# Rebalancing the gathered-row rings (12 and 8 slots to 10 and 10), with the early weight chunks, late weight loads and bias row moved to match

A Trainium2 kernel in raw Bass, reviewed for correctness before it was run.

## The reference

~~~python
import numpy as np
import jax
import jax.numpy as jnp
def _softmax(x, axis=-1):
    return jax.nn.softmax(x, axis=axis)
def _gelu(x):
    return jax.nn.gelu(x, approximate=True)
def _silu(x):
    return jax.nn.silu(x)
def _sigmoid(x):
    return jax.nn.sigmoid(x)
def _layernorm(x, axis=-1, eps=1e-05):
    m = jnp.mean(x, axis=axis, keepdims=True)
    v = jnp.var(x, axis=axis, keepdims=True)
    return (x - m) / jnp.sqrt(v + eps)
def _scatter_add(tgt, idx, src, axis=0):
    return tgt.at[idx].add(src)
def _segment_sum(src, seg, n):
    return jax.ops.segment_sum(src, seg, n)
kernel_name = 'mk_gnn_preln_d2_gnn_r64_27f813'
def setup_inputs(seed: int=0):
    np.random.seed(seed)
    _w = jnp.asarray
    def _rec_inputs():
        import jax
        import jax.numpy as jnp
        _gk = jax.random.key(seed)
        x = -0.0003929 + 0.9999 * jax.random.normal(jax.random.fold_in(_gk, 1), (256, 1024), jnp.float32)
        _s = jax.random.randint(jax.random.fold_in(_gk, 2), (4096,), 0, 256, jnp.int32)
        _d = jax.random.randint(jax.random.fold_in(_gk, 3), (4096,), 0, 256, jnp.int32)
        _loop = jnp.arange(256, dtype=jnp.int32)
        src = jnp.concatenate([_s, _d, _loop])
        dst = jnp.concatenate([_d, _s, _loop])
        _o = jnp.argsort(dst, stable=True)
        src = src[_o]
        dst = dst[_o]
        edge_weight = -0.000130211 + 0.031236 * jax.random.normal(jax.random.fold_in(_gk, 13), (8448,), jnp.float32)
        return (x, src, dst, edge_weight)
    x, src, dst, edge_weight = _rec_inputs()
    def _L0_gnn_setup():
        import jax, jax.numpy as jnp
        import numpy as np
        NH, NO = (64, 192)
        N = NH + NO
        E_HH, E_OO, E_HO = (128, 640, 256)
        E = E_HH + E_OO + E_HO
        D = 1024
        key = jax.random.key(seed)
        ks = jax.random.split(key, 12)
        w = lambda k, s: jax.random.normal(k, s, jnp.float32) * 0.02
        return {'n_f': jax.random.normal(ks[0], (N, D), jnp.float32), 'W_hh': w(ks[1], (2 * D, D)), 'b_hh': jnp.zeros((D,), jnp.float32), 'W_oo': w(ks[2], (2 * D, D)), 'b_oo': jnp.zeros((D,), jnp.float32), 'W_ho': w(ks[3], (2 * D, D)), 'b_ho': jnp.zeros((D,), jnp.float32), 'W_a': w(ks[4], (D, 1)), 'b_a': jnp.zeros((1,), jnp.float32), 'W_hn': w(ks[5], (2 * D, D)), 'b_hn': jnp.zeros((D,), jnp.float32), 'W_on': w(ks[6], (2 * D, D)), 'b_on': jnp.zeros((D,), jnp.float32), 'edge_src': jax.random.randint(ks[7], (E,), 0, N, jnp.int32), 'edge_dst': jax.random.randint(ks[8], (E,), 0, N, jnp.int32)}
    _L0_gnn_all = _L0_gnn_setup()
    _L0_gnn_in = {k: v for k, v in _L0_gnn_all.items() if k in ('W_hh', 'b_hh', 'W_oo', 'b_oo', 'W_ho', 'b_ho', 'W_a', 'b_a', 'W_hn', 'b_hn', 'W_on', 'b_on')}
    del _L0_gnn_all
    def _L1_gnn_setup():
        import jax, jax.numpy as jnp
        import numpy as np
        INDIM = 1024
        OUTDIM = 1024
        NNZ = 1024
        N = 50000
        key = jax.random.key(seed)
        k1, k2, k3, k4, k5 = jax.random.split(key, 5)
        x = jax.random.normal(k1, (N, INDIM), dtype=jnp.float32)
        stdv = np.sqrt(6.0 / (INDIM + OUTDIM))
        nnz_weight = jax.random.uniform(k2, (NNZ,), dtype=jnp.float32, minval=-stdv, maxval=stdv)
        bias = jax.random.normal(k3, (OUTDIM,), dtype=jnp.float32) * 0.02
        row = jax.random.randint(k4, (NNZ,), 0, OUTDIM, dtype=jnp.int64)
        col = jax.random.randint(k5, (NNZ,), 0, INDIM, dtype=jnp.int64)
        edge_index = jnp.stack([row, col])
        return {'x': x, 'nnz_weight': nnz_weight, 'bias': bias, 'edge_index': edge_index}
    _L1_gnn_all = _L1_gnn_setup()
    _L1_gnn_in = {k: v for k, v in _L1_gnn_all.items() if k in ('bias',)}
    del _L1_gnn_all
    return {'x': x, 'src': src, 'dst': dst, 'edge_weight': edge_weight, 'L0_gnn_W_hh': _L0_gnn_in['W_hh'], 'L0_gnn_b_hh': _L0_gnn_in['b_hh'], 'L0_gnn_W_oo': _L0_gnn_in['W_oo'], 'L0_gnn_b_oo': _L0_gnn_in['b_oo'], 'L0_gnn_W_ho': _L0_gnn_in['W_ho'], 'L0_gnn_b_ho': _L0_gnn_in['b_ho'], 'L0_gnn_W_a': _L0_gnn_in['W_a'], 'L0_gnn_b_a': _L0_gnn_in['b_a'], 'L0_gnn_W_hn': _L0_gnn_in['W_hn'], 'L0_gnn_b_hn': _L0_gnn_in['b_hn'], 'L0_gnn_W_on': _L0_gnn_in['W_on'], 'L0_gnn_b_on': _L0_gnn_in['b_on'], 'L1_gnn_bias': _L1_gnn_in['bias']}
def reference(x, src, dst, edge_weight, L0_gnn_W_hh, L0_gnn_b_hh, L0_gnn_W_oo, L0_gnn_b_oo, L0_gnn_W_ho, L0_gnn_b_ho, L0_gnn_W_a, L0_gnn_b_a, L0_gnn_W_hn, L0_gnn_b_hn, L0_gnn_W_on, L0_gnn_b_on, L1_gnn_bias):
    import jax
    import jax.numpy as jnp
    def _L0_gnn_ref(n_f, W_hh, b_hh, W_oo, b_oo, W_ho, b_ho, W_a, b_a, W_hn, b_hn, W_on, b_on, edge_src, edge_dst):
        import jax, jax.numpy as jnp
        import numpy as np
        NH, NO = (64, 192)
        N = NH + NO
        E_HH, E_OO, E_HO = (128, 640, 256)
        E = E_HH + E_OO + E_HO
        D = 1024
        feat = jnp.concatenate([n_f[edge_src], n_f[edge_dst]], axis=1)
        e_hh = jax.nn.relu(feat[:E_HH] @ W_hh + b_hh)
        e_oo = jax.nn.relu(feat[E_HH:E_HH + E_OO] @ W_oo + b_oo)
        e_ho = jax.nn.relu(feat[E_HH + E_OO:] @ W_ho + b_ho)
        e_f = jnp.concatenate([e_hh, e_oo, e_ho], axis=0)
        logit = (e_f @ W_a + b_a)[:, 0]
        m = jax.lax.stop_gradient(jax.ops.segment_max(logit, edge_dst, num_segments=N))
        ex = jnp.exp(logit - m[edge_dst])
        den = jax.ops.segment_sum(ex, edge_dst, num_segments=N)
        alpha = ex / den[edge_dst]
        z_f = jax.ops.segment_sum(alpha[:, None] * n_f[edge_src], edge_dst, num_segments=N)
        nf2 = jnp.concatenate([n_f, z_f], axis=1)
        h_new = jax.nn.relu(nf2[:NH] @ W_hn + b_hn)
        o_new = jax.nn.relu(nf2[NH:] @ W_on + b_on)
        return jnp.concatenate([h_new, o_new], axis=0)
    def _L1_gnn_ref(x, nnz_weight, bias, edge_index):
        import jax, jax.numpy as jnp
        import numpy as np
        INDIM = 1024
        OUTDIM = 1024
        NNZ = 1024
        N = 50000
        row, col = (edge_index[0], edge_index[1])
        W = jnp.zeros((OUTDIM, INDIM), dtype=nnz_weight.dtype).at[row, col].add(nnz_weight)
        return x @ W.T + bias
    edge_index = jnp.stack([src, dst])
    h = jnp.maximum(_layernorm(x, axis=-1), 0.0)
    x = x + _L0_gnn_ref(h, L0_gnn_W_hh, L0_gnn_b_hh, L0_gnn_W_oo, L0_gnn_b_oo, L0_gnn_W_ho, L0_gnn_b_ho, L0_gnn_W_a, L0_gnn_b_a, L0_gnn_W_hn, L0_gnn_b_hn, L0_gnn_W_on, L0_gnn_b_on, src, dst)
    h = jnp.maximum(_layernorm(x, axis=-1), 0.0)
    x = x + _L1_gnn_ref(h, edge_weight, L1_gnn_bias, edge_index)
    return x
_drawn_inputs = setup_inputs
def setup_inputs(seed=0):
    import zlib
    import numpy as np
    out = dict(_drawn_inputs(seed))
    spreads = {'L0_gnn_b_hh': (0.0, 2.0),
     'L0_gnn_b_oo': (0.0, 2.0),
     'L0_gnn_b_ho': (0.0, 0.8),
     'L0_gnn_b_hn': (0.0, 0.1),
     'L0_gnn_b_on': (0.0, 0.1)}
    factors = {'L0_gnn_W_hh': 21.838,
     'L0_gnn_W_oo': 8.0,
     'L0_gnn_W_ho': 8.0,
     'L0_gnn_W_a': 8.0,
     'L1_gnn_bias': 2.968}
    for name, (base, spread) in spreads.items():
        noise = np.random.default_rng([zlib.crc32(name.encode()), seed]).standard_normal(out[name].shape)
        drawn = base * np.exp(spread * noise) if base else spread * noise
        out[name] = jnp.asarray(drawn.astype(out[name].dtype))
    for name, factor in factors.items():
        out[name] = (out[name] * factor).astype(out[name].dtype)
    return out
~~~

## The kernel before

This version passed the check below.

Parts that the change does not touch are left out, as marked.

~~~python
import concourse.bass as bass
from concourse import mybir
from contextlib import ExitStack
P = 128
N = 256
NT = N // P
D = 1024
KC = D // P
HALF = 512
E = 8448
ET = E // P
NH = 64
OO_TILES = 5
BEFORE_OO = 48
HO = list(range(1 + OO_TILES, ET))
OO = list(range(1, 1 + OO_TILES))
LOT = 3
HH_LOT = 6
def lots():
    end = len(HO) - LOT
    parts = [HO[i:i + LOT] for i in range(0, BEFORE_OO, LOT)] + [OO[:LOT], OO[LOT:]]
    parts += [HO[i:i + LOT] for i in range(BEFORE_OO, end, LOT)] + [HO[end:end + 2], HO[end + 2:]]
    parts.insert(HH_LOT, [0])
    return parts
LOTS = lots()
NLOTS = len(LOTS)
EARLY = list(range(1 + OO_TILES))
ENTRY = [len(EARLY) + sum(map(len, LOTS[:g])) for g in range(NLOTS + 1)]
COUNTED = EARLY + [t for lot in LOTS for t in lot if t > OO_TILES]
NTH = {t: i for i, t in enumerate(COUNTED)}
LTH = {t: i for i, t in enumerate(t for lot in LOTS for t in lot)}
LAST_OO = [OO[-1] in lot for lot in LOTS].index(True)
GATHERED = [t for lot in LOTS for t in lot if t != 0]
PLACE = {t: i for i, t in enumerate(GATHERED)}
WSLOTS = 5
HALVES = 4
NP = 12
NQ = 8
RING = 9
WRING = 6
LRING = 6
SPLIT = 2 * KC
HH = 2 * KC
PLAIN = 3 * KC
JOBS = 4 * KC
PRE_HEAD = 5
PRE = PRE_HEAD + 4
TOPS = SPLIT + HH - PRE + PLAIN
CHUNKS = TOPS + 2 * KC
PACE = [2, 1, 2, 1, 2] * 3 + [1, 1, 2, 2, 1]
JOBS_FROM = 3
JOBS_IN = [0] * JOBS_FROM + PACE + [0] * (NLOTS - JOBS_FROM - len(PACE))
LATE_TOP, LAST_TOP = 5, 6
FREED = len(GATHERED) - NP
LAST_SLOT = [(FREED + n) % NP for n in range(2 * (KC - LAST_TOP))]
ROWS_AT = FREED + len(LAST_SLOT)
ROW_SLOT = ROWS_AT % NP
HN_AT = ROWS_AT + NT
HN_IN_GP = 4
HN_SLOT = [(HN_AT + k) % NP for k in range(HN_IN_GP)]
BREP_AT = HN_AT + HN_IN_GP
BREP_SLOT = BREP_AT % NP
BIASES = 5
LOW0 = 32
NEG = -3.0e38
EPS = 1e-5
TAIL = (0, 1)
FREED_Q = len(GATHERED) - NQ
LATE_TILES, LAST_TILES, HN_TILES = 56, 61, 62
assert BREP_AT < len(GATHERED)
assert FREED_Q % NQ + 3 <= NQ
assert ROW_SLOT + NT <= NP
def uses_before(q):
    gone = q - WSLOTS
    if gone < SPLIT:
        return gone + 1
    return gone + PRE + 1 if gone < TOPS else TOPS + PRE + (gone - TOPS) // 2 + 1
def gnn_block(nc, x, edge_ids, edge_w, weights, bias_rows, w_a, b_a, l1_bias, out):
    f32, f32r, bf16, i32 = mybir.dt.float32, mybir.dt.float32r, mybir.dt.bfloat16, mybir.dt.int32
    ALU = mybir.AluOpType
    ACT = mybir.ActivationFunctionType
    AX = mybir.AxisListType
    h_rows = nc.dram_tensor("h_rows", (N, D), f32, kind="Internal").ap()
    p_ho = nc.dram_tensor("p_ho", (N, D), f32, kind="Internal").ap()
    q_ho = nc.dram_tensor("q_ho", (N, D), f32, kind="Internal").ap()
    p_oo = nc.dram_tensor("p_oo", (N, D), f32, kind="Internal").ap()
    q_oo = nc.dram_tensor("q_oo", (N, D), f32, kind="Internal").ap()
    by_tile = lambda t: t.rearrange("(a p) d -> p a d", p=P)
    ctx = ExitStack()
    with ctx:
        sb = lambda name, shape, dt: ctx.enter_context(nc.sbuf_tensor(name, shape, dt))
        pb = lambda name, shape, dt: ctx.enter_context(nc.psum_tensor(name, shape, dt))
        sem = lambda name: ctx.enter_context(nc.semaphore(name))
        def shared(*makes):
            with ExitStack() as part:
                return [part.enter_context(nc.sbuf_tensor(*m)) for m in makes]
# ... lines 97 to 99 left out
        T = sb("T", [P, 3, NT, D], f32)
        W = sb("W", [P, WSLOTS, D], f32)
        hT = sb("hT", [P, KC, N], f32)
        Wh, Wl, hTh, hTl = shared(("Wh", [P, HALVES, D], f32r), ("Wl", [P, HALVES, D], f32r),
                                  ("hTh", [P, KC, N], f32r), ("hTl", [P, KC, N], f32r))
        _, inv, off, Z, Ex, zT = shared(("gq_low", [P, FREED_Q % NQ, D], f32), ("inv", [P, NT, N], f32),
                                           ("off", [P, NT, N], f32), ("Z", [P, NT, N], f32), ("Ex", [P, NT, N], f32),
                                           ("zT", [P, KC, NH], f32))
        Gq = sb("Gq", [P, NQ, D], f32)
        RW = sb("RW", [P, WRING, 2, N], f32r)
        _, pre_l = shared(("rl_low", [P, D], f32), ("pre_l", [P, 2, D], f32))
        RL = sb("RL", [P, LRING, 2, N], f32r)
        xs, h = shared(("xs", [P, NT, D], f32), ("h", [P, NT, D], f32))
        _, hs = shared(("gp_low", [P, NP - 2, D], f32), ("hs", [P, 2, D], f32))
        Gp = sb("Gp", [P, NP, D], f32)
        top_w = [Gp[:, slot, :] for slot in LAST_SLOT]
        hn_w = [Gp[:, slot, :] for slot in HN_SLOT]
        hn_w += [W[:, (TOPS + 2 * LAST_TOP + n) % WSLOTS, :] for n in range(KC - HN_IN_GP)]
        rows_h = Gp[:, ROW_SLOT:ROW_SLOT + NT, :]
        brep = Gp[:, BREP_SLOT, :]
        wa = sb("wa", [P, D], f32)
        biases = sb("biases", [LOW0 + 32, D], f32r)
        selr = sb("selr", [LOW0 + 32, BIASES], f32r)
        ids = sb("ids", [P, ET, 2], i32)
        idf = sb("idf", [P, ET, 2], f32)
        ewh = sb("ewh", [P, ET], f32r)
        ewl = sb("ewl", [P, ET], f32r)
        selk = sb("selk", [LOW0 + 32, 3 * NH], f32r)
        sel = sb("sel", [LOW0 + 32, BIASES], f32)
        ident = sb("ident", [P, P], f32)
        iota = sb("iota", [P, N], f32)
        zero = sb("zero", [P, HALF], bf16)
        bar = sb("bar", [P, 1], f32)
        st = sb("st", [P, NT, 2, 6], f32)
        mv = sb("mv", [P, NT, 2], f32)
        sd = sb("sd", [P, NT], f32)
        rs = sb("rs", [P, NT], f32)
        nb = sb("nb", [P, NT], f32)
# ... lines 138 to 142 left out
        lgh = sb("lgh", [P, 2, LOT], f32r)
        lgl = sb("lgl", [P, 2, LOT], f32)
        ew = sb("ew", [P, ET], f32)
        brow, = shared(("brow", [LOW0 + 32, D], f32))
        few = sb("few", [P, 2, NT, N], f32)
        pre_f, = shared(("pre_f", [P, 3, D], f32))
        L_few = sb("L_few", [P, 2, NT, N], f32)
        inv_few = sb("inv_few", [P, 2, NT, N], f32)
        off_few = sb("off_few", [P, 2, NT, N], f32)
        mx = sb("mx", [P, 2, NT], f32)
        nm = sb("nm", [P, 2, NT], f32)
        ed = sb("ed", [P, NT], f32)
        fall = sb("fall", [P, NT], f32)
        ohd = sb("ohd", [P, RING, N], f32r)
        ohs = sb("ohs", [P, RING, N], f32r)
        A = sb("A", [P, NT, N], f32)
        den = sb("den", [P, NT], f32)
        pre = [pre_f[:, n, :] for n in (1, 2, 0)] + [pre_l[:, n, :] for n in range(2)]
        pre += [Gq[:, HALVES + n, :] for n in range(PRE - PRE_HEAD)]
        psG = pb("psG", [P, 4, HALF], f32)
        psB = pb("psB", [P, 2, HALF], f32)
        psA = pb("psA", [P, NT, N], f32)
        psW = pb("psW", [P, NT, N], f32)
        lower, upper = slice(0, NH), slice(NH, P)
        psC = psB[:, 0, :].rearrange("p (c n) -> p c n", n=N)
        psF = psB[:, 1, :].rearrange("p (c n) -> p c n", n=N)
        psS = psB[:, 0, N:N + 2 * 6]
        whole = lambda ps: ps[:, :, :].rearrange("p c n -> p (c n)")
        hT_banks = [psB[:, 0, :], psB[:, 1, :], whole(psA), whole(psW)]
        s_x = [sem(f"x_in{t}") for t in range(NT)]
        s_ids, s_ew, s_wa, s_small = map(sem, ("ids_in", "ew_in", "wa_in", "small_in"))
        s_w = [sem(f"w_in{i}") for i in range(WSLOTS)]
        s_pre = [sem(f"early_w_in{n}") for n in range(PRE)]
        s_hi, s_lo, s_wused = sem("w_high_made"), sem("w_low_made"), sem("w_used")
        s_lb, s_const, s_eps, s_pool = sem("l1_bias_in"), sem("const_made"), sem("eps_made"), sem("pool_step")
        s_idf = sem("ids_as_float")
        s_hst, s_hg = sem("h_stored"), [sem("hsrc_in"), sem("hdst_in")]
        s_tab = [sem("p_ho_stored"), sem("q_ho_stored"), sem("p_oo_stored"), sem("q_oo_stored")]
        s_gp = [sem(f"p_rows{i}") for i in range(NP)]
        s_gq = [sem(f"q_rows{i}") for i in range(NQ)]
        s_sum, s_used = sem("rows_added"), sem("rows_used")
        s_v = sem("vector_step")
        s_h, s_hT, s_hTc, s_hTl, s_hTf = sem("h_made"), sem("hT_made"), sem("hT_high"), sem("hT_low"), sem("hT_copied")
# ... lines 186 to 200 left out
        s_Wd, s_st2, s_sd2, s_nb2, s_h2 = sem("Wd_copied"), sem("var2"), sem("std2"), sem("norm2"), sem("h2_made")
        s_h2T, s_h2Tc, s_y, s_o, s_out = sem("h2T_made"), sem("h2T_copied"), sem("y_made"), sem("out_ready"), sem("out_stored")
        s_var, s_sd, s_nb = sem("var1"), sem("std1"), sem("norm1")
        s_half, s_evd = sem("first_rows_ready"), sem("odd_banks_copied")
        s_cm, s_fewc = sem("counts_guarded"), sem("few_counted")
        s_hn, s_hr = [sem(f"hn_weights_in{k}") for k in range(KC)], sem("rows_again")
        s_top = [sem(f"last_top_in{n}") for n in range(len(LAST_SLOT))]
        s_selk = sem("kinds_of_rows")
        s_zT, s_zTc, s_stp, s_sts = sem("sumsT_made"), sem("sumsT_copied"), sem("piece_stats"), sem("stats_moved")
        ALL_JOBS = SPLIT + HH + JOBS
        block = ctx.enter_context(nc.Block())
        @block.sync
        def _(sp):
            for t in range(NT):
                sp.dma_start(xs[:, t, :], by_tile(x)[:, t, :]).then_inc(s_x[t], 16)
            def load(q):
                row = (q if q < SPLIT else q + PRE) * P
                sp.dma_start(W[:, q % WSLOTS, :], weights[row:row + P, :]).then_inc(s_w[q % WSLOTS], 16)
            sp.dma_start(ids[:, :, :], edge_ids).then_inc(s_ids, 16)
            for q in range(WSLOTS):
                load(q)
            sp.dma_start(ew[:, :], edge_w).then_inc(s_ew, 16)
            sp.wait_ge(s_const, 1)
            for p0 in (0, LOW0):
                sp.dma_start(brow[p0:p0 + BIASES, :], bias_rows).then_inc(s_small, 16)
            sp.dma_start(bar[:, :], b_a.broadcast_to((P, 1))).then_inc(s_small, 16)
            for q in range(WSLOTS, TOPS + 2 * LATE_TOP):
                if q - WSLOTS < SPLIT:
                    sp.wait_ge(s_lo, q - WSLOTS + 1)
                else:
                    sp.wait_ge(s_wused, uses_before(q))
                load(q)
                if HALVES < q < SPLIT and q % 2 and q // 2 - 2 < PRE_HEAD or SPLIT <= q < SPLIT + PRE - PRE_HEAD:
                    n = q // 2 - 2 if q < SPLIT else PRE_HEAD + q - SPLIT
                    if q >= SPLIT:
                        sp.wait_ge(s_wused, q - HALVES + 1)
                    sp.dma_start(pre[n], weights[(SPLIT + n) * P:(SPLIT + n + 1) * P, :]).then_inc(s_pre[n], 16)
                if q == 2 * WSLOTS:
                    sp.dma_start(wa[:, :], w_a.broadcast_to((P, D))).then_inc(s_wa, 16)
            def load_top(k):
                for q in range(TOPS + 2 * k, TOPS + 2 * k + 2):
                    sp.wait_ge(s_wused, uses_before(q))
                    load(q)
            def load_last(n):
                sp.wait_ge(s_used, FREED + n + 1)
                row = (TOPS + PRE + 2 * LAST_TOP + n) * P
                sp.dma_start(top_w[n], weights[row:row + P, :]).then_inc(s_top[n], 16)
            def load_hn(k):
                if k < HN_IN_GP:
                    sp.wait_ge(s_used, HN_AT + k + 1)
                else:
                    sp.wait_ge(s_wused, uses_before(TOPS + 2 * LAST_TOP + k - HN_IN_GP))
                sp.dma_start(hn_w[k], weights[(CHUNKS + PRE + k) * P:(CHUNKS + PRE + k + 1) * P, :]
                             ).then_inc(s_hn[k], 16)
            sp.wait_ge(s_sum, LATE_TILES)
            load_top(LATE_TOP)
            sp.wait_ge(s_sum, LAST_TILES)
            for n in range(len(LAST_SLOT)):
                load_last(n)
            sp.wait_ge(s_sum, HN_TILES)
            sp.wait_ge(s_hst, 16)
            sp.wait_ge(s_used, ROWS_AT + NT)
            sp.dma_start(rows_h, by_tile(h_rows)).then_inc(s_hr, 16)
            for k in range(KC):
                load_hn(k)
            sp.wait_ge(s_used, BREP_AT + 1)
            sp.dma_start(brep, l1_bias.broadcast_to((P, D))).then_inc(s_lb, 16)
            sp.wait_ge(s_tab[2], 16)
            sp.dma_start(x1[:, 1, :], x[P:N, :]).then_inc(s_xlo, 16)
            sp.dma_start(x1[:, 0, 0:HALF], x[0:P, 0:HALF]).then_inc(s_xlo, 16)
            for rows, place_of in ((lower, upper), (upper, lower)):
                sp.dma_start(x1[place_of, 0, HALF:D], x[rows, HALF:D]).then_inc(s_xlo, 16)
            sp.wait_ge(s_ylo, 1)
            sp.dma_start(out[0:P, N:HALF], x1[:, 0, N:HALF]).then_inc(s_out, 16)
            for rows, place_of in ((lower, upper), (upper, lower)):
                sp.dma_start(out[rows, HALF:D], x1[place_of, 0, HALF:D]).then_inc(s_out, 16)
            sp.wait_ge(s_ylo, 2)
            sp.dma_start(out[P:N, N:D], x1[:, 1, N:D]).then_inc(s_out, 16)
            for n, t in enumerate(TAIL):
                sp.wait_ge(s_o, n + 1)
                sp.dma_start(by_tile(out)[:, t, 0:N], x1[:, t, 0:N]).then_inc(s_out, 16)
            sp.wait_ge(s_out, 16 * (2 * NT + 2))
        @block.gpsimd
        def _(pool):
# ... lines 285 to 291 left out
            nc.gpsimd.iota(iota[:, :], pattern=[[1, N]], base=0, channel_multiplier=0,
                           allow_small_or_imprecise_dtypes=True)
            pool.wait_ge(s_pool, 3)
            nc.gpsimd.affine_select(out=ident[:, :], in_=ident[:, :], compare_op=ALU.not_equal, fill=1.0, base=0,
                                    pattern=[[-1, P]], channel_multiplier=1)
            nc.gpsimd.affine_select(out=sel[:, :], in_=sel[:, :], compare_op=ALU.not_equal, fill=1.0, base=0,
                                    pattern=[[-1, BIASES]], channel_multiplier=1).then_inc(s_pool, 1)
            pool.wait_ge(s_pool, 4)
            nc.gpsimd.affine_select(out=sel[:, :], in_=sel[:, :], compare_op=ALU.not_equal, fill=1.0, base=-LOW0,
                                    pattern=[[-1, BIASES]], channel_multiplier=1).then_inc(s_const, 1)
            pool.wait_ge(s_ids, 16)
            nc.gpsimd.tensor_copy(idf[:, :, :], ids[:, :, :]).then_inc(s_idf, 1)
            pool.wait_ge(s_hst, 16)
            for c in range(2):
                nc.gpsimd.indirect_dma_start(out=hs[:, c, :], out_offset=None, in_=h_rows,
                                             in_offset=bass.IndirectOffsetOnAxis(ap=ids[:, 0, c:c + 1], axis=0)
                                             ).then_inc(s_hg[c], 16)
            def p_rows(i):
                if i >= NP:
                    pool.wait_ge(s_used, i - NP + 1)
                elif i == 0:
                    pool.wait_ge(s_tab[0], 32)
                    pool.wait_ge(s_hT, 4)
                elif i == NP - 2:
                    pool.wait_ge(s_hsT, 4)
                t = GATHERED[i]
                if t == 1:
                    pool.wait_ge(s_tab[2], 16)
                nc.gpsimd.indirect_dma_start(out=Gp[:, i % NP, :], out_offset=None, in_=p_oo if t <= OO_TILES else p_ho,
                                             in_offset=bass.IndirectOffsetOnAxis(ap=ids[:, t, 0:1], axis=0)
                                             ).then_inc(s_gp[i % NP], 16)
            def q_rows(i):
                if i >= NQ:
                    pool.wait_ge(s_sum, i - NQ + 1)
                elif i == 0:
                    pool.wait_ge(s_tab[1], 32)
                elif i >= HALVES:
                    pool.wait_ge(s_wused, SPLIT + PRE_HEAD + i - HALVES + 1)
                t = GATHERED[i]
                if t == 1:
                    pool.wait_ge(s_tab[3], 16)
                nc.gpsimd.indirect_dma_start(out=Gq[:, i % NQ, :], out_offset=None, in_=q_oo if t <= OO_TILES else q_ho,
                                             in_offset=bass.IndirectOffsetOnAxis(ap=ids[:, t, 1:2], axis=0)
                                             ).then_inc(s_gq[i % NQ], 16)
            for i in range(NP):
                p_rows(i)
            for i in range(NQ):
                q_rows(i)
            for i in range(NQ, len(GATHERED)):
                q_rows(i)
                if i - NQ + NP < len(GATHERED):
                    p_rows(i - NQ + NP)
        @block.scalar
        def _(act):
            act.wait_ge(s_eps, 1)
# ... lines 347 to 355 left out
            def high(q):
                act.wait_ge(s_w[q % WSLOTS], 16 * (q // WSLOTS + 1))
                if q >= HALVES:
                    act.wait_ge(s_wused, q - HALVES + 1)
                nc.scalar.copy(Wh[:, q % HALVES, :], W[:, q % WSLOTS, :]).then_inc(s_hi, 1)
            def highs(q0, q1):
                for q in range(q0, q1):
                    high(q)
            def evac_even(unit):
                for t in range(NT):
                    if t == 0:
                        act.wait_ge(s_half, unit + 1)
                    else:
                        act.wait_ge(s_wused, (unit + 1) * KC)
                    nc.scalar.copy(T[:, unit, t, 0:HALF], psG[:, 2 * t, :]).then_inc(s_evac, 1)
                    act.wait_ge(s_evac, 2 * unit + t + 1)
                    act.wait_ge(s_evd, 2 * unit + t + 1)
                    act.dma_start(by_tile((p_ho, q_ho)[unit])[:, t, :], T[:, unit, t, :]).then_inc(s_tab[unit], 16)
            def evac(jobs, table):
                act.wait_ge(s_wused, jobs)
                for b in range(2 * NT):
                    nc.scalar.copy(T[:, table, b // 2, b % 2 * HALF:(b % 2 + 1) * HALF], psG[:, b, :]
# ... lines 378 to 406 left out
            for n, row in enumerate((2, 3, 2)):
                nc.scalar.copy(selk[:, n * NH:(n + 1) * NH], sel[:, row:row + 1].broadcast_to((LOW0 + 32, NH))
                               ).then_inc(s_selk, 1)
            def weight_products(first, tiles):
                for i, t in enumerate(tiles):
                    w = NTH[t]
                    act.wait_ge(s_ohs, first + i + 1)
                    if w >= WRING:
                        act.wait_ge(s_counted, w - WRING + 1)
                    for half, val in enumerate((ewh, ewl)):
                        last = nc.scalar.activation(RW[:, w % WRING, half, :], ohs[:, (first + i) % RING, :].bitcast(f32),
                                                    ACT.Copy, scale=val[:, t:t + 1].bitcast(f32))
                    last.then_inc(s_wprod, 1)
            def logit_product(g, i, half, val):
                n = LTH[LOTS[g][i]]
                if half == 0 and n >= LRING:
                    act.wait_ge(s_placed, n - LRING + 1)
                elif half == 0:
                    act.wait_ge(s_wused, SPLIT + PRE_HEAD)
                return nc.scalar.activation(RL[:, n % LRING, half, :], ohs[:, (ENTRY[g] + i) % RING, :].bitcast(f32),
                                            ACT.Copy, scale=val[:, g % 2, i:i + 1])
            def logit_products(g):
                size, first = len(LOTS[g]), LTH[LOTS[g][0]]
                if LOTS[g][0]:
                    act.wait_ge(s_used, PLACE[LOTS[g][-1]] + 1)
                else:
                    act.wait_ge(s_hh, 1)
                nc.scalar.copy(lgh[:, g % 2, 0:size], lg[:, g % 2, 0:size]).then_inc(s_lgh, 1)
                logit_product(g, 0, 0, lg)
                act.wait_ge(s_lgh, g + 1)
                for i in range(size):
                    nc.scalar.activation(lgl[:, g % 2, i:i + 1], lgh[:, g % 2, i:i + 1].bitcast(f32), ACT.Identity,
                                         bias=lg[:, g % 2, i:i + 1], scale=-1.0).then_inc(s_lgl, 1)
                for i in range(size):
                    if i:
                        logit_product(g, i, 0, lg)
                    act.wait_ge(s_lgl, first + i + 1)
# ... lines 444 to 460 left out
            for g in range(NLOTS):
                if g + 1 < NLOTS - 1:
                    lot_weights(g + 1)
                if g == NLOTS - 3:
                    lot_weights(g + 2)
                elif g == NLOTS - 2:
                    guard_counts()
                logit_products(g)
                if g == 1:
                    act.wait_ge(s_wused, SPLIT + HH)
                    for half in range(2):
                        nc.scalar.copy(T[:, 2, 0, half * HALF:(half + 1) * HALF], psG[:, half, :]).then_inc(s_hhc, 1)
                if g == HH_LOT or g == LAST_OO:
                    act.wait_ge(s_placed, LTH[LOTS[g][-1]] + 1)
                    nc.scalar.copy(L_few[:, g // LAST_OO, :, :], psF).then_inc(s_Lfew, 1)
                done += JOBS_IN[g]
                if g - LAST_OO == 1:
                    act.wait_ge(s_ef, 1)
                    for c in range(NT):
                        nc.scalar.activation(L_few[:, :, c, :], L_few[:, :, c, :], ACT.Exp, bias=nm[:, 0, c:c + 1]
                                             ).then_inc(s_exf, 1)
                if JOBS_IN[g] and done % KC == 0 and done < JOBS:
                    u = done // KC - 1
                    if u < 2:
                        act.wait_ge(s_tab[u], 32)
                    evac(SPLIT + HH + done, u)
                    if u < 2:
                        store(8 + 4 * u, u, (p_oo, q_oo)[u], s_tab[2 + u])
# ... lines 489 to 513 left out
        def _(dve):
# ... lines 515 to 540 left out
            def low(q):
                dve.wait_ge(s_hi, q + 1)
                nc.vector.tensor_tensor(Wl[:, q % HALVES, :], W[:, q % WSLOTS, :], Wh[:, q % HALVES, :].bitcast(f32),
                                        ALU.subtract).then_inc(s_lo, 1)
            for b in range(4):
# ... lines 546 to 555 left out
            def evac_odd(unit):
                for t in range(NT):
                    if t == 0:
                        dve.wait_ge(s_half, unit + 1)
                    else:
                        dve.wait_ge(s_wused, (unit + 1) * KC)
                    nc.vector.tensor_copy(T[:, unit, t, HALF:D], psG[:, 2 * t + 1, :]).then_inc(s_evd, 1)
            for k in range(KC):
# ... lines 564 to 572 left out
            def onehot(n, tile):
                if RING <= n < RING + len(EARLY):
                    dve.wait_ge(s_counted, n + 1 - RING)
                elif n >= RING:
                    dve.wait_ge(s_placed, n + 1 - RING - len(EARLY))
                nc.vector.tensor_scalar(ohs[:, n % RING, :], iota[:, :], idf[:, tile, 0:1], None, ALU.is_equal
                                        ).then_inc(s_ohs, 1)
                nc.vector.tensor_scalar(ohd[:, n % RING, :], iota[:, :], idf[:, tile, 1:2], None, ALU.is_equal
                                        ).then_inc(s_ohd, 1)
            def total(i):
                dve.wait_ge(s_gp[i % NP], 16 * (i // NP + 1))
                dve.wait_ge(s_gq[i % NQ], 16 * (i // NQ + 1))
                nc.vector.tensor_tensor(Gp[:, i % NP, :], Gp[:, i % NP, :], Gq[:, i % NQ, :], ALU.add).then_inc(s_sum, 1)
            def logit(i, col):
                dve.wait_ge(s_sum, i + 1)
                nc.vector.scalar_tensor_tensor(out=Gp[:, i % NP, :], in0=Gp[:, i % NP, :], scalar=0.0, in1=wa[:, :],
                                               op0=ALU.max, op1=ALU.mult, accum_out=col).then_inc(s_used, 1)
            def hh_logit(col):
                dve.wait_ge(s_hhc, 2)
# ... lines 592 to 594 left out
            def lot_onehots(g, k0, k1):
                if g < NLOTS:
                    for k in range(k0, min(k1, len(LOTS[g]))):
                        onehot(ENTRY[g] + k, LOTS[g][k])
            def lot_start(g):
                if g < NLOTS and LOTS[g][0]:
                    total(PLACE[LOTS[g][0]])
            def lot_logits(g):
                if g >= 2:
                    dve.wait_ge(s_lprod, LTH[LOTS[g - 2][-1]] + 1)
                for k, t in enumerate(LOTS[g]):
                    if t and k:
                        total(PLACE[t])
                    if g < NLOTS - 3:
                        lot_onehots(g + 1, k, k + 1 if k + 1 < len(LOTS[g]) else LOT)
                    col = lg[:, g % 2, k:k + 1]
                    if t:
                        logit(PLACE[t], col)
                    else:
                        hh_logit(col)
                    if g == NLOTS - 3 and k == 0:
                        lot_onehots(g + 1, 0, LOT)
                        lot_onehots(g + 2, 0, LOT)
            def few_counts():
                dve.wait_ge(s_few, 2)
                dve.wait_ge(s_wused, SPLIT + 2)
                chain(nc.vector.tensor_scalar(inv_few[:, :, :, :], few[:, :, :, :], 1.0, None, ALU.max))
                chain(nc.vector.reciprocal(inv_few[:, :, :, :], inv_few[:, :, :, :]))
# ... lines 623 to 643 left out
            for g in range(NLOTS):
                lot_logits(g)
                lot_start(g + 1)
                if g - LAST_OO == 1:
                    few_max()
                elif g - LAST_OO == 2:
                    few_sums()
            def inverse(c, c0, c1):
# ... lines 652 to 707 left out
            for t in TAIL:
                nc.vector.tensor_tensor(x1[:, t, N:D], x1[:, t, N:D], brep[:, N:D], ALU.add).then_inc(s_ylo, 1)
            for n, t in enumerate(TAIL):
                dve.wait_ge(s_y, n + 1)
                nc.vector.tensor_tensor(x1[:, t, 0:N], x1[:, t, 0:N], (psW, psA)[t][:, 0, :], ALU.add).then_inc(s_o, 1)
        @block.tensor
        def _(pe):
# ... lines 715 to 726 left out
            def free(bank, unit):
                if unit < 2:
                    pe.wait_ge(s_evd if bank % 2 else s_evac, 2 * unit + bank // 2 + 1)
                else:
                    pe.wait_ge(s_evac, 4 * unit - 4 + bank + 1)
            def split_chunk(q, k, opened):
                pe.wait_ge(s_lo, q + 1)
                s = q % HALVES
                for t in range(NT):
                    cols = slice(t * P, (t + 1) * P)
                    for n, (lhs, rhs) in enumerate(((hTh, Wh), (hTh, Wl), (hTl, Wh))):
                        for half in range(2):
                            ins = nc.tensor.matmul(psG[:, 2 * t + half, :], lhs[:, k, cols],
                                                   rhs[:, s, half * HALF:(half + 1) * HALF],
                                                   start=not opened and k == 0 and n == 0,
                                                   stop=k == KC - 1 and n == 2, skip_group_check=True)
                    if k == KC - 1 and t == 0:
                        ins.then_inc(s_half, 1)
                ins.then_inc(s_wused, 1)
            def bias(row, rows, bank, unit):
                for half in range(2):
# ... lines 748 to 778 left out
            def chunk_in(q):
                pe.wait_ge(s_w[q % WSLOTS], 16 * (q // WSLOTS + 1))
            def place(maps, bank, slot):
                for c in range(NT):
# ... lines 783 to 798 left out
            def early_counts():
                clear(psB[:, 1, :])
                clear(psB[:, 0, :])
                pe.wait_ge(s_ohs, len(EARLY))
                pe.wait_ge(s_ohd, len(EARLY))
                for n, t in enumerate(EARLY):
                    last = place([ohs[:, n % RING, :]], psF if t == 0 else psC, n % RING)
                    if t in (0, OO[-1]):
                        last.then_inc(s_fewc, 1)
            def lot_count(g):
                if g < NLOTS and LOTS[g][0] > OO_TILES:
                    count(ENTRY[g], LOTS[g])
            def lot_place(g):
                for i, t in enumerate(LOTS[g]):
                    n = LTH[t]
                    if t == 0:
                        pe.wait_ge(s_few, 1)
                        clear(psB[:, 1, :])
                    elif t == 1:
                        pe.wait_ge(s_Lfew, 1)
                        clear(psB[:, 1, :])
                    bank = psF if t <= OO_TILES else psA
                    pe.wait_ge(s_lprod, n + 1)
                    place([RL[:, n % LRING, half, :] for half in range(2)], bank, (ENTRY[g] + i) % RING
# ... lines 823 to 826 left out
            for c in range(2):
                for k in range(KC):
                    n = c * KC + k
                    q = SPLIT + n - PRE
                    if n < PRE:
                        pe.wait_ge(s_pre[n], 16)
                    else:
                        chunk_in(q)
                    rows = pre[n] if n < PRE else W[:, q % WSLOTS, :]
                    for half in range(2):
                        last = nc.tensor.matmul(psG[:, half, :], hsT[:, c, k, :], rows[:, half * HALF:(half + 1) * HALF],
                                                start=False, stop=c == 1 and k == KC - 1, skip_group_check=True)
                    last.then_inc(s_wused, 1)
                    i = n - 2
                    if 0 <= i < len(EARLY):
                        count(i, EARLY[i:i + 1])
                    elif i == 6:
                        lot_count(0)
                    elif i == 8:
                        lot_count(1)
                    elif i == 9:
                        lot_place(0)
            def job(j):
                u, k = divmod(j, KC)
                if u < 3:
                    q = SPLIT + HH - PRE + j
                    s = q % WSLOTS
                    chunk_in(q)
                    if u == 0 and k == 0:
                        pe.wait_ge(s_hhc, 2)
                        free(2, 1)
                        free(3, 1)
                    if u == 1 and k == 0:
                        for t in range(NT):
                            bias(4, everyone, 2 * t, 2)
                    for t in range(NT):
                        for half in range(2):
                            if u > 1 and k == 0:
                                free(2 * t + half, 1 + u)
                            last = nc.tensor.matmul(psG[:, 2 * t + half, :], hT[:, k, t * P:(t + 1) * P],
                                                    W[:, s, half * HALF:(half + 1) * HALF],
                                                    start=u != 1 and k == 0, stop=k == KC - 1, skip_group_check=True)
                    last.then_inc(s_wused, 1)
                    return
                q = TOPS + 2 * k
                if k == 0:
                    bias(3, everyone, 2, 4)
                    pe.wait_ge(s_selk, 3)
                    for half in range(2):
                        free(half, 4)
                        nc.tensor.matmul(psG[:, half, :], selk[:, half * NH:half * NH + P],
                                         biases[:, half * HALF:(half + 1) * HALF], start=True, stop=False,
                                         skip_group_check=True)
                if k < LAST_TOP:
                    chunk_in(q)
                    on, hn = W[:, q % WSLOTS, :], W[:, (q + 1) % WSLOTS, :]
                else:
                    n = 2 * (k - LAST_TOP)
                    pe.wait_ge(s_top[n], 16)
                    on, hn = top_w[n], top_w[n + 1]
                for half in range(2):
                    nc.tensor.matmul(psG[:, 2 + half, :], hT[:, k, P:N], on[:, half * HALF:(half + 1) * HALF],
                                     start=False, stop=False, skip_group_check=True)
                if k < LAST_TOP:
                    chunk_in(q + 1)
                else:
                    pe.wait_ge(s_top[n + 1], 16)
                for half in range(2):
# ... lines 895 to 897 left out
                    last = nc.tensor.matmul(psG[(upper, lower)[half], half, :], hT[:, k, NH:P], on[:, cols],
                                            start=False, stop=False, skip_group_check=True)
                last.then_inc(s_wused, 1)
            pe.wait_ge(s_hTf, 4)
            jobs = iter(range(JOBS))
# ... lines 903 to 958 left out
            def second_bias(t):
                nc.tensor.matmul((psW, psA)[t][:, 0, :], unit[0:1, 0:1].broadcast_to((1, P)), brep[0:1, 0:N],
                                 start=True, stop=False, skip_group_check=True)
            pe.wait_ge(s_Wd, 1)
# ... lines 963 to 995 left out
def kernel(**inputs):
# ... lines 997 to 1000 left out
    D_ = 1024
# ... lines 1002 to 1017 left out
    aps = [nc.dram_tensor(k, v.shape, mybir.dt.from_np(v.dtype), kind="ExternalInput").ap() for k, v in arrays.items()]
    out = nc.dram_tensor("out", a["x"].shape, mybir.dt.float32, kind="ExternalOutput").ap()
# ... lines 1020 to 1022 left out
~~~

## The change

The two rings of gathered rows are evened out, `NP = 10` and `NQ = 10`, within the same SBUF space, so that the q-row gathers can run further ahead. The two slots gained by `Gq` also hold two more early weight chunks, raising `PRE_HEAD` from 5 to 7 so that the HH product starts with more weights on chip. The late users of freed `Gp` slots (last top weights, HN weights, reloaded h rows) are re-placed in the smaller ring. The replicated L1 bias moves to a freed `W` slot.

~~~diff
--- before.py
+++ after.py
@@ -33,18 +33,18 @@
 GATHERED = [t for lot in LOTS for t in lot if t != 0]
 PLACE = {t: i for i, t in enumerate(GATHERED)}
 WSLOTS = 5
 HALVES = 4
-NP = 12
-NQ = 8
+NP = 10
+NQ = 10
 RING = 9
 WRING = 6
 LRING = 6
 SPLIT = 2 * KC
 HH = 2 * KC
 PLAIN = 3 * KC
 JOBS = 4 * KC
-PRE_HEAD = 5
+PRE_HEAD = 7
 PRE = PRE_HEAD + 4
 TOPS = SPLIT + HH - PRE + PLAIN
 CHUNKS = TOPS + 2 * KC
 PACE = [2, 1, 2, 1, 2] * 3 + [1, 1, 2, 2, 1]
@@ -52,23 +52,24 @@
 JOBS_IN = [0] * JOBS_FROM + PACE + [0] * (NLOTS - JOBS_FROM - len(PACE))
 LATE_TOP, LAST_TOP = 5, 6
 FREED = len(GATHERED) - NP
 LAST_SLOT = [(FREED + n) % NP for n in range(2 * (KC - LAST_TOP))]
-ROWS_AT = FREED + len(LAST_SLOT)
+HN_IN_GP = 4
+HN_FIRST = FREED + len(LAST_SLOT)
+ROWS_AT = HN_FIRST + 1
 ROW_SLOT = ROWS_AT % NP
-HN_AT = ROWS_AT + NT
-HN_IN_GP = 4
-HN_SLOT = [(HN_AT + k) % NP for k in range(HN_IN_GP)]
-BREP_AT = HN_AT + HN_IN_GP
-BREP_SLOT = BREP_AT % NP
+HN_AT = [HN_FIRST] + [ROWS_AT + NT + k for k in range(HN_IN_GP - 1)]
+HN_SLOT = [at % NP for at in HN_AT]
+BREP_Q = TOPS + 2 * LAST_TOP + KC - HN_IN_GP
 BIASES = 5
 LOW0 = 32
 NEG = -3.0e38
 EPS = 1e-5
 TAIL = (0, 1)
 FREED_Q = len(GATHERED) - NQ
 LATE_TILES, LAST_TILES, HN_TILES = 56, 61, 62
-assert BREP_AT < len(GATHERED)
+assert HN_AT[-1] < len(GATHERED)
+assert KC - HN_IN_GP < WSLOTS
 assert FREED_Q % NQ + 3 <= NQ
 assert ROW_SLOT + NT <= NP
 def uses_before(q):
     gone = q - WSLOTS
@@ -115,9 +116,9 @@
         top_w = [Gp[:, slot, :] for slot in LAST_SLOT]
         hn_w = [Gp[:, slot, :] for slot in HN_SLOT]
         hn_w += [W[:, (TOPS + 2 * LAST_TOP + n) % WSLOTS, :] for n in range(KC - HN_IN_GP)]
         rows_h = Gp[:, ROW_SLOT:ROW_SLOT + NT, :]
-        brep = Gp[:, BREP_SLOT, :]
+        brep = W[:, BREP_Q % WSLOTS, :]
         wa = sb("wa", [P, D], f32)
         biases = sb("biases", [LOW0 + 32, D], f32r)
         selr = sb("selr", [LOW0 + 32, BIASES], f32r)
         ids = sb("ids", [P, ET, 2], i32)
@@ -157,8 +158,9 @@
         ohs = sb("ohs", [P, RING, N], f32r)
         A = sb("A", [P, NT, N], f32)
         den = sb("den", [P, NT], f32)
         pre = [pre_f[:, n, :] for n in (1, 2, 0)] + [pre_l[:, n, :] for n in range(2)]
+        pre += [Gq[:, 2 * HALVES + n, :] for n in range(2)]
         pre += [Gq[:, HALVES + n, :] for n in range(PRE - PRE_HEAD)]
         psG = pb("psG", [P, 4, HALF], f32)
         psB = pb("psB", [P, 2, HALF], f32)
         psA = pb("psA", [P, NT, N], f32)
@@ -215,8 +217,10 @@
                 sp.dma_start(xs[:, t, :], by_tile(x)[:, t, :]).then_inc(s_x[t], 16)
             def load(q):
                 row = (q if q < SPLIT else q + PRE) * P
                 sp.dma_start(W[:, q % WSLOTS, :], weights[row:row + P, :]).then_inc(s_w[q % WSLOTS], 16)
+            def load_pre(n):
+                sp.dma_start(pre[n], weights[(SPLIT + n) * P:(SPLIT + n + 1) * P, :]).then_inc(s_pre[n], 16)
             sp.dma_start(ids[:, :, :], edge_ids).then_inc(s_ids, 16)
             for q in range(WSLOTS):
                 load(q)
             sp.dma_start(ew[:, :], edge_w).then_inc(s_ew, 16)
@@ -229,13 +233,15 @@
                     sp.wait_ge(s_lo, q - WSLOTS + 1)
                 else:
                     sp.wait_ge(s_wused, uses_before(q))
                 load(q)
-                if HALVES < q < SPLIT and q % 2 and q // 2 - 2 < PRE_HEAD or SPLIT <= q < SPLIT + PRE - PRE_HEAD:
-                    n = q // 2 - 2 if q < SPLIT else PRE_HEAD + q - SPLIT
-                    if q >= SPLIT:
-                        sp.wait_ge(s_wused, q - HALVES + 1)
-                    sp.dma_start(pre[n], weights[(SPLIT + n) * P:(SPLIT + n + 1) * P, :]).then_inc(s_pre[n], 16)
+                if HALVES < q < SPLIT and q % 2:
+                    load_pre(q // 2 - 2)
+                if q == SPLIT - 1:
+                    load_pre(PRE_HEAD - 1)
+                if SPLIT <= q < SPLIT + PRE - PRE_HEAD:
+                    sp.wait_ge(s_wused, q - HALVES + 1)
+                    load_pre(PRE_HEAD + q - SPLIT)
                 if q == 2 * WSLOTS:
                     sp.dma_start(wa[:, :], w_a.broadcast_to((P, D))).then_inc(s_wa, 16)
             def load_top(k):
                 for q in range(TOPS + 2 * k, TOPS + 2 * k + 2):
@@ -246,9 +252,9 @@
                 row = (TOPS + PRE + 2 * LAST_TOP + n) * P
                 sp.dma_start(top_w[n], weights[row:row + P, :]).then_inc(s_top[n], 16)
             def load_hn(k):
                 if k < HN_IN_GP:
-                    sp.wait_ge(s_used, HN_AT + k + 1)
+                    sp.wait_ge(s_used, HN_AT[k] + 1)
                 else:
                     sp.wait_ge(s_wused, uses_before(TOPS + 2 * LAST_TOP + k - HN_IN_GP))
                 sp.dma_start(hn_w[k], weights[(CHUNKS + PRE + k) * P:(CHUNKS + PRE + k + 1) * P, :]
                              ).then_inc(s_hn[k], 16)
@@ -262,9 +268,9 @@
             sp.wait_ge(s_used, ROWS_AT + NT)
             sp.dma_start(rows_h, by_tile(h_rows)).then_inc(s_hr, 16)
             for k in range(KC):
                 load_hn(k)
-            sp.wait_ge(s_used, BREP_AT + 1)
+            sp.wait_ge(s_wused, uses_before(BREP_Q))
             sp.dma_start(brep, l1_bias.broadcast_to((P, D))).then_inc(s_lb, 16)
             sp.wait_ge(s_tab[2], 16)
             sp.dma_start(x1[:, 1, :], x[P:N, :]).then_inc(s_xlo, 16)
             sp.dma_start(x1[:, 0, 0:HALF], x[0:P, 0:HALF]).then_inc(s_xlo, 16)
@@ -324,8 +330,10 @@
                 if i >= NQ:
                     pool.wait_ge(s_sum, i - NQ + 1)
                 elif i == 0:
                     pool.wait_ge(s_tab[1], 32)
+                elif i >= 2 * HALVES:
+                    pool.wait_ge(s_wused, SPLIT + PRE_HEAD - 2 + i - 2 * HALVES + 1)
                 elif i >= HALVES:
                     pool.wait_ge(s_wused, SPLIT + PRE_HEAD + i - HALVES + 1)
                 t = GATHERED[i]
                 if t == 1:
@@ -421,9 +429,9 @@
                 n = LTH[LOTS[g][i]]
                 if half == 0 and n >= LRING:
                     act.wait_ge(s_placed, n - LRING + 1)
                 elif half == 0:
-                    act.wait_ge(s_wused, SPLIT + PRE_HEAD)
+                    act.wait_ge(s_wused, SPLIT + 5)
                 return nc.scalar.activation(RL[:, n % LRING, half, :], ohs[:, (ENTRY[g] + i) % RING, :].bitcast(f32),
                                             ACT.Copy, scale=val[:, g % 2, i:i + 1])
             def logit_products(g):
                 size, first = len(LOTS[g]), LTH[LOTS[g][0]]
~~~

## The check

The check is the build for the chip, then a run in the instruction-level simulator with its race detector on. The run must end, and the outputs must be finite and agree with the reference within bounds. The ways it can end:

A. it passes
B. a data race: two accesses to the same memory (SBUF, PSUM or DRAM) that nothing orders, a PSUM bank conflict among them
C. a semaphore race: a wait that different increments can meet, or an increment or clear that is not ordered with a wait and can change what the wait sees
D. deadlock or hang: instructions wait on each other for ever, whether the build finds the cycle, the simulator stops, or the run times out
E. NaN or inf turns up in an output or on the way
F. wrong values: finite, but they differ from the reference by more than the check allows
G. a read of memory that was never written or still holds another tile's data, or an access out of bounds
H. the build refuses the kernel: no space, an operand or instruction that the hardware rules do not allow, or a check of the builder such as low-precision accumulation
I. the chip stops the program with an error

## The review, before the run

**Memory map.** `shared` releases its tensors at once, so later allocations lie over them. In units of D floats from the base of `Wh`: `Wh` 0–4, `Wl` 4–8, `hTh` 8–10, `hTl` 10–12.
- Before: `Gq` 0–8, `RW` 8–11, `RL` 11–14, `Gp` 14–26.
- After: `Gq` 0–10, `RW` 10–13, `RL` 13–16, `Gp` 16–26.

The total is unchanged, so space is not a concern. The old waits confirm the map: the `Gq[4..7]` preloads wait `s_wused >= q - HALVES + 1`, exactly the last use of each `Wl` slot. The new `Gq[8]` and `Gq[9]` lie over `hTh`: slot 8 over k = 0..3, slot 9 over k = 4..7.

**Early weights in `Gq[8]` and `Gq[9]` (least trust).** `pre[5]` and `pre[6]` are now `Gq[:, 2 * HALVES + n, :]`.
- Writer: SP at q = 15 issues `load_pre(q // 2 - 2)`, which is `load_pre(5)`, then `load_pre(PRE_HEAD - 1)`, which is `load_pre(6)`.
- The only wait on that trip is `sp.wait_ge(s_lo, q - WSLOTS + 1)`, so `s_lo >= 11`. `load_pre` itself waits for nothing.
- `s_lo >= 11` implies `high(10)` ran, which implies only `s_wused >= 7`.
- Reader: PE in `split_chunk` reads `lhs[:, k, cols]` with `hTh` for chunks 0..15. The last reads of k = 0..3 are in chunks 8..11, and of k = 4..7 in chunks 12..15.
- Safe values would be `s_wused >= 12` for slot 8 and 16 for slot 9. Nothing supplies them.

Chunk 15 makes it plain. It needs `low(15)`, which needs `high(15)`, which needs `load(15)` to land. SP issues `load(15)` immediately before these two preloads. The DMA into `hTh[:, 4..7]` is therefore in flight while chunk 15 has not started, and nothing orders it against the matmuls of chunks 12..15. Chunk 11 against slot 8 has the same gap. The preloads of `pre[7..10]` do carry a `s_wused` wait; these two do not. The race detector should report DMA write against PE read; without it the q_ho table would also be wrong.

**Other preloads.** `pre[0..2]` in `pre_f` and `pre[3..4]` in `pre_l` (now 14–16) lie outside `Wh`..`hTl`. `pre[7..10]` over `Wl` wait `s_wused` 13..16, which is correct.

**Gathers over the preloads.** `q_rows(8)` and `q_rows(9)` wait 22 and 23, the completions of HH chunks n = 5 and 6. `q_rows(4..7)` wait 24..27, matching n = 7..10. Slots 0..3 wait for `s_tab[1]`. Safe.

**RL over `pre_l`.** `s_wused >= SPLIT + 5` covers n = 3 and 4. Safe.

**W ring.** `PRE = 11`, `TOPS = 45`. `uses_before(21)` = 28, and q = 16 is consumed at n = 11, giving 28. Safe.

**Gp tail.** `FREED = 55`; top slots 5..8; HN slots 9, 2, 3, 4 at tiles 59, 62, 63, 64; rows in slots 0 and 1 after `s_used >= 62`. The slots are disjoint, and the highest wait is 65 of 65 increments. `hs` is now at slots 8 and 9, guarded by `i == NP - 2`. Safe.

**Bias row.** `BREP_Q = 61` gives slot 1, while `hn_w[4..7]` take slots 2, 3, 4, 0. `uses_before(61)` = 62 is the k = 5 top job, the last reader of q = 56 in that slot. Safe.

**`inv`, `off`, `Z`, `Ex`, `zT`.** They now sit in `Gq[5..7]`, last used by tiles 55..57, earlier than the old 57..59. Safe.

**Deadlock.** The pool order keeps gathers behind sums already issued. The SP tail waits on `s_used` and `s_wused` values that do not depend on the loads behind them. No cycle was found.

**Numerics and shapes.** No arithmetic, dtype or operand shape changed.

Chances: A 4%, B 88%, C 1%, D 2%, E 1%, F 2%, G 1%, H 1%, I 0%.

Forecast: B

## The result

The version read memory that it had not written, or went out of bounds.

~~~text
RuntimeError: Attempt to read data for sbuf tensor hTh (id: 18) accessed memory that's potentially conflicting with
  - Gq (line 92, 
~~~

## The repair

A later version passed the same check. Against the failing version:

~~~diff
--- before.py
+++ after.py
@@ -37,20 +37,20 @@
 NP = 10
 NQ = 10
 RING = 9
 WRING = 6
 LRING = 6
 SPLIT = 2 * KC
 HH = 2 * KC
 PLAIN = 3 * KC
 JOBS = 4 * KC
-PRE_HEAD = 7
-PRE = PRE_HEAD + 4
+PRE_HEAD = 6
+PRE = PRE_HEAD + 6
 TOPS = SPLIT + HH - PRE + PLAIN
 CHUNKS = TOPS + 2 * KC
 PACE = [2, 1, 2, 1, 2] * 3 + [1, 1, 2, 2, 1]
 JOBS_FROM = 3
 JOBS_IN = [0] * JOBS_FROM + PACE + [0] * (NLOTS - JOBS_FROM - len(PACE))
 LATE_TOP, LAST_TOP = 5, 6
 FREED = len(GATHERED) - NP
 LAST_SLOT = [(FREED + n) % NP for n in range(2 * (KC - LAST_TOP))]
 HN_IN_GP = 4
@@ -102,19 +102,19 @@
         W = sb("W", [P, WSLOTS, D], f32)
         hT = sb("hT", [P, KC, N], f32)
         Wh, Wl, hTh, hTl = shared(("Wh", [P, HALVES, D], f32r), ("Wl", [P, HALVES, D], f32r),
                                   ("hTh", [P, KC, N], f32r), ("hTl", [P, KC, N], f32r))
         _, inv, off, Z, Ex, zT = shared(("gq_low", [P, FREED_Q % NQ, D], f32), ("inv", [P, NT, N], f32),
                                            ("off", [P, NT, N], f32), ("Z", [P, NT, N], f32), ("Ex", [P, NT, N], f32),
                                            ("zT", [P, KC, NH], f32))
         Gq = sb("Gq", [P, NQ, D], f32)
         RW = sb("RW", [P, WRING, 2, N], f32r)
-        _, pre_l = shared(("rl_low", [P, D], f32), ("pre_l", [P, 2, D], f32))
+        pre_l, = shared(("pre_l", [P, 3, D], f32))
         RL = sb("RL", [P, LRING, 2, N], f32r)
         xs, h = shared(("xs", [P, NT, D], f32), ("h", [P, NT, D], f32))
         _, hs = shared(("gp_low", [P, NP - 2, D], f32), ("hs", [P, 2, D], f32))
         Gp = sb("Gp", [P, NP, D], f32)
         top_w = [Gp[:, slot, :] for slot in LAST_SLOT]
         hn_w = [Gp[:, slot, :] for slot in HN_SLOT]
         hn_w += [W[:, (TOPS + 2 * LAST_TOP + n) % WSLOTS, :] for n in range(KC - HN_IN_GP)]
         rows_h = Gp[:, ROW_SLOT:ROW_SLOT + NT, :]
         brep = W[:, BREP_Q % WSLOTS, :]
@@ -152,20 +152,19 @@
         off_few = sb("off_few", [P, 2, NT, N], f32)
         mx = sb("mx", [P, 2, NT], f32)
         nm = sb("nm", [P, 2, NT], f32)
         ed = sb("ed", [P, NT], f32)
         fall = sb("fall", [P, NT], f32)
         ohd = sb("ohd", [P, RING, N], f32r)
         ohs = sb("ohs", [P, RING, N], f32r)
         A = sb("A", [P, NT, N], f32)
         den = sb("den", [P, NT], f32)
-        pre = [pre_f[:, n, :] for n in (1, 2, 0)] + [pre_l[:, n, :] for n in range(2)]
-        pre += [Gq[:, 2 * HALVES + n, :] for n in range(2)]
+        pre = [pre_f[:, n, :] for n in (1, 2, 0)] + [pre_l[:, n, :] for n in range(3)]
         pre += [Gq[:, HALVES + n, :] for n in range(PRE - PRE_HEAD)]
         psG = pb("psG", [P, 4, HALF], f32)
         psB = pb("psB", [P, 2, HALF], f32)
         psA = pb("psA", [P, NT, N], f32)
         psW = pb("psW", [P, NT, N], f32)
         lower, upper = slice(0, NH), slice(NH, P)
         psC = psB[:, 0, :].rearrange("p (c n) -> p c n", n=N)
         psF = psB[:, 1, :].rearrange("p (c n) -> p c n", n=N)
         psS = psB[:, 0, N:N + 2 * 6]
@@ -230,23 +229,24 @@
             sp.dma_start(bar[:, :], b_a.broadcast_to((P, 1))).then_inc(s_small, 16)
             for q in range(WSLOTS, TOPS + 2 * LATE_TOP):
                 if q - WSLOTS < SPLIT:
                     sp.wait_ge(s_lo, q - WSLOTS + 1)
                 else:
                     sp.wait_ge(s_wused, uses_before(q))
                 load(q)
                 if HALVES < q < SPLIT and q % 2:
                     load_pre(q // 2 - 2)
-                if q == SPLIT - 1:
-                    load_pre(PRE_HEAD - 1)
-                if SPLIT <= q < SPLIT + PRE - PRE_HEAD:
+                elif SPLIT <= q < SPLIT + HALVES:
                     sp.wait_ge(s_wused, q - HALVES + 1)
                     load_pre(PRE_HEAD + q - SPLIT)
+                elif q == SPLIT + HALVES:
+                    for n in range(PRE_HEAD + HALVES, PRE):
+                        load_pre(n)
                 if q == 2 * WSLOTS:
                     sp.dma_start(wa[:, :], w_a.broadcast_to((P, D))).then_inc(s_wa, 16)
             def load_top(k):
                 for q in range(TOPS + 2 * k, TOPS + 2 * k + 2):
                     sp.wait_ge(s_wused, uses_before(q))
                     load(q)
             def load_last(n):
                 sp.wait_ge(s_used, FREED + n + 1)
                 row = (TOPS + PRE + 2 * LAST_TOP + n) * P
@@ -325,20 +325,18 @@
                     pool.wait_ge(s_tab[2], 16)
                 nc.gpsimd.indirect_dma_start(out=Gp[:, i % NP, :], out_offset=None, in_=p_oo if t <= OO_TILES else p_ho,
                                              in_offset=bass.IndirectOffsetOnAxis(ap=ids[:, t, 0:1], axis=0)
                                              ).then_inc(s_gp[i % NP], 16)
             def q_rows(i):
                 if i >= NQ:
                     pool.wait_ge(s_sum, i - NQ + 1)
                 elif i == 0:
                     pool.wait_ge(s_tab[1], 32)
-                elif i >= 2 * HALVES:
-                    pool.wait_ge(s_wused, SPLIT + PRE_HEAD - 2 + i - 2 * HALVES + 1)
                 elif i >= HALVES:
                     pool.wait_ge(s_wused, SPLIT + PRE_HEAD + i - HALVES + 1)
                 t = GATHERED[i]
                 if t == 1:
                     pool.wait_ge(s_tab[3], 16)
                 nc.gpsimd.indirect_dma_start(out=Gq[:, i % NQ, :], out_offset=None, in_=q_oo if t <= OO_TILES else q_ho,
                                              in_offset=bass.IndirectOffsetOnAxis(ap=ids[:, t, 1:2], axis=0)
                                              ).then_inc(s_gq[i % NQ], 16)
             for i in range(NP):
@@ -424,19 +422,19 @@
                     for half, val in enumerate((ewh, ewl)):
                         last = nc.scalar.activation(RW[:, w % WRING, half, :], ohs[:, (first + i) % RING, :].bitcast(f32),
                                                     ACT.Copy, scale=val[:, t:t + 1].bitcast(f32))
                     last.then_inc(s_wprod, 1)
             def logit_product(g, i, half, val):
                 n = LTH[LOTS[g][i]]
                 if half == 0 and n >= LRING:
                     act.wait_ge(s_placed, n - LRING + 1)
                 elif half == 0:
-                    act.wait_ge(s_wused, SPLIT + 5)
+                    act.wait_ge(s_wused, SPLIT + PRE_HEAD)
                 return nc.scalar.activation(RL[:, n % LRING, half, :], ohs[:, (ENTRY[g] + i) % RING, :].bitcast(f32),
                                             ACT.Copy, scale=val[:, g % 2, i:i + 1])
             def logit_products(g):
                 size, first = len(LOTS[g]), LTH[LOTS[g][0]]
                 if LOTS[g][0]:
                     act.wait_ge(s_used, PLACE[LOTS[g][-1]] + 1)
                 else:
                     act.wait_ge(s_hh, 1)
                 nc.scalar.copy(lgh[:, g % 2, 0:size], lg[:, g % 2, 0:size]).then_inc(s_lgh, 1)
~~~

## Which parts matter

Each of these was run through the same check:

- the repair without its part at lines 433 to 433 (from `act.wait_ge(s_wused, SPLIT + 5)`) of the failing version: passed the check
- only the part of the repair at lines 161 to 162 (from `pre = [pre_f[:, n, :] for n in (1, 2, 0)] + [pre_l[:, n, :] for n in r`) of the failing version: was refused by the build ("IndexError: index 2 for dimension 1 is out of range [0, 2) for [128, 2, 1024]. Note bass does not support negative indexing. /   line 1027, in kernel: gnn_block(nc, *aps, out) /   line 161, in gnn_block: pre = [pre_f[:, n, :] for n in (1, 2, 0)] + [pre_l[:, n, :] for n in range(3)]")
- the repair without its part at lines 46 to 47 (from `PRE_HEAD = 7`) of the failing version: was refused by the build ("IndexError: list index out of range /   line 1026, in kernel: gnn_block(nc, *aps, out) /   line 213, in gnn_block: @block.sync")
- the repair without its part at lines 111 to 111 (from `_, pre_l = shared(("rl_low", [P, D], f32), ("pre_l", [P, 2, D], f32))`) of the failing version: was refused by the build ("IndexError: index 2 for dimension 1 is out of range [0, 2) for [128, 2, 1024]. Note bass does not support negative indexing. /   line 1026, in kernel: gnn_block(nc, *aps, out) /   line 161, in gnn_block: pre = [pre_f[:, n, :] for n in (1, 2, 0)] + [pre_l[:, n, :] for n in range(3)]")
- the repair without its part at lines 239 to 244 (from `if q == SPLIT - 1:`) of the failing version: failed with a data race ("RaceCondition: Single-core race (core 0) / WRITE(pre_l) without proper synchronization with prior op WRITE(pre_l) that updates early_w_in5 to 16, but this WRITE only waited on early_w_in5 >= 0. Both are SDMA packets (numbered per (queue, engine) ring, over the whole run, in the order their producers registered them): prior is packets on HWDGE queue of SP (qSPDynamicHW) engines 0,1,2,3,4,5,6,7,8,9,10,11,12,13,14,15 (#29 on engine 0); current is packets on HWDGE queue of SP (qSPDynamicHW) engines 0,1,2,3,4,5,6,7,8,9,10,11,12,13,14,15 (#30 on engine 0): sam")
- the repair without its part at lines 334 to 335 (from `elif i >= 2 * HALVES:`) of the failing version: failed with a data race ("RaceCondition: Single-core race (core 0) / WRITE(Gq) without proper synchronization with prior op READ(Gq) which is PE instruction #310, but this WRITE is only synchronized with PE instructions through #309. The current op is SDMA packets on SWDGE queue 0 (qPoolDynamic) engines 0,1,2,3,4,5,6,7,8,9,10,11,12,13,14,15 (#20 on engine 0). / Prior Instruction I-2741 :  PE Matmult wait:S[early_w_in10]>=16 out=[dt.float32@psG_set:[[2048, 128], [1, 512]]] in=[dt.float32@Gq_set+8192:[[10240, 128], [1, 512]], dt.float32@hsT_set+1280:[[2048, 128], [1, 128]]] start_t")

## Why

`shared` releases its tensors when it returns, so `Gq` is allocated from the same base as `Wh`. In units of `D` floats, `Wh` fills 0 to 4, `Wl` 4 to 8, `hTh` 8 to 10 and `hTl` 10 to 12. With `NQ = 8`, `Gq` ended where `hTh` begins. With `NQ = 10`, `Gq[8]` and `Gq[9]` lie exactly on `hTh`: slot 8 on k = 0..3 and slot 9 on k = 4..7.

The change puts weights into those slots: `pre += [Gq[:, 2 * HALVES + n, :] for n in range(2)]` makes them `pre[5]` and `pre[6]`. SP loads both on trip q = 15. `load_pre(q // 2 - 2)` gives n = 5, and `load_pre(PRE_HEAD - 1)` gives n = 6.

The only wait on that trip is `sp.wait_ge(s_lo, q - WSLOTS + 1)`, that is `s_lo >= 11`. It proves `high(10)` has run, and with it, by the lines shown, only `s_wused >= 7`.

PE still reads `hTh` in `split_chunk` up to chunk 15. Chunks 8..11 read the slot 8 part for the last time and chunks 12..15 the slot 9 part. Chunk 15 cannot start before `load(15)` has landed and `high(15)` and `low(15)` have run, while the two preloads are issued directly behind `load(15)`.

So weights land on `hTh` before its last reads. The simulator then refuses a read of `hTh` whose bytes `Gq` has claimed, which is the printed message. The gathers are not the writers: `q_rows(8)` and `q_rows(9)` wait for `s_wused` 22 and 23, past all 16 split chunks.

The repair changes which chunks sit there and when they load.
- `pre_l` grows to three rows, and `PRE_HEAD = 6` places n = 3, 4, 5 in it. Nothing loaded before the split ends is left in `Gq[8]` or `Gq[9]`.
- `PRE = PRE_HEAD + 6` puts n = 6..9 in `Gq[4..7]`, and n = 10 and 11 in `Gq[8]` and `Gq[9]`.
- `elif q == SPLIT + HALVES` loads n = 10 and 11 at q = 20. Trip q = 19 has already waited for `s_wused >= 16`, so SP program order puts both loads after the last split chunk.

This is a cure: the overlay write now has an order behind the last `hTh` read.

The runs of parts show that the rest follows from the renumbering. The new `pre` list needs the new `pre_l` and the new `PRE_HEAD` and `PRE`, or an index goes out of range. Keeping the old load lines calls `load_pre(5)` twice at q = 15, and the run fails with two unordered writes of `pre_l`.

Keeping the old `elif i >= 2 * HALVES` makes `q_rows(8)` wait for 21, while `pre[10]` in its slot is last read by the chunk that raises `s_wused` to 27. That run raced against a PE read of `Gq_set+8192`, which is slot 8. This wait was right for the failing version's own numbering.

Moving the wait in `logit_product` from `SPLIT + 5` to `SPLIT + PRE_HEAD` is not needed to pass: the repair that kept `SPLIT + 5` passed. In the repair `pre[5]` lies under `RL` slots 4 and 5. Those are written in lot 1, after `s_used >= 6`, which needs `q_rows(5)` and its wait for 24.

A smaller repair would keep the failing layout and make SP wait for `s_wused >= 16` before `load_pre(5)` and `load_pre(6)` (not run).

The message is cut off. It does not name the reading engine, the chunk, or which of the two slots was met first. No run isolates the missing wait alone.

## On a chip

Yes, unless the timing hides it. Weight rows can replace part of `hTh` before the last of chunks 8..15 has multiplied by it, so the q table built in `T[:, 1]` could be finite but wrong, depending on timing. This rests on the waits in the code and on the page "Trainium Architecture — The Big Picture" of the Trainium skill, which says engines synchronize only through semaphores and that unsynchronized access to the same memory is a real hazard; no chip run is shown.

## The review in hindsight

The review named the cause exactly but chose another letter, B where the result was G. The deciding step was the memory map that put `Gq[8]` and `Gq[9]` on `hTh`, followed by setting the trip q = 15 wait (`s_lo >= 11`, hence `s_wused >= 7`) against the needed 12 and 16.

The step that went wrong was "The race detector should report DMA write against PE read". It took for granted that the ordering check would speak first. The review's own argument pointed elsewhere. `load(15)` comes directly before the two preloads, and chunk 15 must still pass through `high(15)` and `low(15)`, so the overlay write very likely lands before a later `hTh` read. `Gq` and `hTh` are also separate tensors on the same bytes. A read of the old tensor after the new one has been written is a read of memory that another tensor holds, so the read check could stop the run first.

No run shown contradicts its clearances of the other preloads, the gathers and `RL`, but the failing run stopped too early to test the q-row gathers and `RL`.

## What to carry to other kernels

When a ring that overlays earlier buffers grows, list which old tensor lies under each new slot, and find the last reader of each part before giving the slot an early writer. A wait that frees another ring (`s_lo` for `W` here) need not cover the overlaid operand's last reader; the load needs a wait that covers that operand's last consumer, directly or through other engines' waits, or a place in program order behind one. After moving entries between slots, recompute every later wait that names a slot's last reader, since the run that kept the old gather wait raced. If the old tensor is still to be read after the new one is written, expect the refused read as a possible first failure, not only a race report.
